# A change to a kernel

A Trainium2 kernel in Tile. Each change is traced through the code before it is run; then its result is given, and at the end why.

## The inputs

From the reference program:

~~~python
kernel_name = 'mk_gnn_resnorm_d1_gnn_r8_5393a1'
~~~

The reference program's inputs, by name, type and shape:

~~~text
x: float32 [6250, 128]
src: int32 [206250]
dst: int32 [206250]
edge_attr_32: float32 [206250, 32]
edge_attr_32_n2: float32 [206250, 32]
edge_weight: float32 [206250]
L0_gnn_rad_W1: float32 [32, 128]
L0_gnn_rad_b1: float32 [128]
L0_gnn_rad_W2: float32 [128, 128]
L0_gnn_rad_b2: float32 [128]
L0_gnn_sph_W1: float32 [32, 128]
L0_gnn_sph_b1: float32 [128]
L0_gnn_sph_W2: float32 [128, 128]
L0_gnn_sph_b2: float32 [128]
L0_gnn_Wq: float32 [128, 128]
L0_gnn_Wk: float32 [128, 128]
L0_gnn_Wv: float32 [128, 128]
~~~

## The kernel

This version passes the check below.

~~~python
import math
from contextlib import ExitStack
import numpy as np
import concourse.bass as bass
import concourse.tile as tile
from concourse import mybir
from concourse.bass import ds
from concourse.masks import make_identity
from concourse._compat import with_exitstack
F32 = mybir.dt.float32
BF16 = mybir.dt.bfloat16
U8 = mybir.dt.uint8
I32 = mybir.dt.int32
AF = mybir.ActivationFunctionType
OP = mybir.AluOpType
AX = mybir.AxisListType
PSUM = bass.MemoryType.PSUM
DRAM = bass.MemoryType.DRAM
SP = mybir.EngineType.SP
ACT = mybir.EngineType.Activation
WAIT = mybir.DependencyInfo(mybir.DependencyClass.Sync, mybir.DependencyReason.DATA)
P = 128
N = 6250
D = 128
HEADS = 8
HD = D // HEADS
R = 32
E = 206250
GT = 16
QT = 4
NQ = GT // QT
NG = math.ceil(E / (P * GT))
NT = NG * GT
EG = P * GT
EQ = P * QT
QUADS = math.ceil(E / EQ)
PAIRS = math.ceil(NG / 2)
NB = math.ceil(N / P)
NBC = 7
ROWS = (NB + 1) * P
W = 32
LB = 4
ROW_BYTES = 2 * D * 4
XQ = 8
SOON = 24
MSGS = 10
ACTS = 8
RING = 16
XU = 4
WRITE_LAG = 3
READY_LAG = 2
MAGIC = float(0x5f3759df)
CHECK = 20
XL = 3
X_FREE = 2
X_OLD = 10
FEATS_OLD = 5
NEIGHBORS = 16.0
EPS = 1e-5
SCALE = 1.0 / (math.sqrt(HD) * NEIGHBORS)
@with_exitstack
def gnn_kernel(ctx, tc, x, src, dst, weight, edges, rad_W1, rad_b1, rad_W2, rad_b2,
               sph_W1, sph_b1, sph_W2, sph_b2, Wq, Wk, Wv, out):
    nc = tc.nc
    const = ctx.enter_context(tc.tile_pool(name="const", bufs=1))
    dram = ctx.enter_context(tc.tile_pool(name="dram", bufs=1, space=DRAM))
    kv_tab = dram.tile([NB * P, 2 * D], F32, name="kv_tab")
    rel_lin = dram.tile([2, PAIRS, GT, P], BF16, name="rel_lin")
    rel_pair = dram.tile([PAIRS, NQ, NQ, 2, EQ], BF16, name="rel_pair")
    acc = dram.tile([ROWS, D], F32, name="acc")
    wkv = const.tile([P, 2 * D], F32, name="wkv")
    wq = const.tile([P, D], F32, name="wq")
    dst_i = const.tile([P, NT], I32, name="dst_i")
    src_i = const.tile([P, NT], I32, name="src_i")
    src_x = const.tile([P, math.ceil(XQ / NQ) * GT], I32, name="src_x")
    src_s = const.tile([P, SOON * QT], I32, name="src_s")
    scale = const.tile([P, NT], F32, name="scale")
    w1 = const.tile([P, D], F32, name="w1")
    w2 = const.tile([P, 2, D], F32, name="w2")
    b1 = const.tile([P, 2], F32, name="b1")
    b2 = const.tile([P, 2], F32, name="b2")
    bsum = const.tile([P, 1], F32, name="bsum")
    brow = const.tile([P, QT, D], BF16, name="brow")
    onesb = const.tile([P, P], BF16, name="onesb")
    ident = const.tile([P, P], F32, name="ident")
    col = const.tile([P, P], F32, name="col")
    row = const.tile([P, 1], F32, name="row")
    roww = const.tile([P, 1], F32, name="roww")
    ones = const.tile([P, P], F32, name="ones")
    eps = const.tile([P, 1], F32, name="eps")
    rel = const.tile([P, NT], F32, name="rel")
    gb_i = const.tile([1, NG], I32, name="gb_i")
    off = const.tile([P, NG, NQ], F32, name="off")
    rowq = const.tile([P, NG], F32, name="rowq")
    rowp = const.tile([P, NG], F32, name="rowp")
    gb = const.tile([P, NG], F32, name="gb")
    step = const.tile([P, NG - 1], F32, name="step")
    ends = const.tile([P, 8], F32, name="ends")
    general = const.tile([1, 1], I32, name="general")
    gp = ctx.enter_context(tc.tile_pool(name="group", bufs=2))
    ep = ctx.enter_context(tc.tile_pool(name="edge", bufs=2))
    acts = [ep.tile([P, EQ], F32, name=f"act_{n}", bufs=1) for n in range(ACTS)]
    aux = ctx.enter_context(tc.tile_pool(name="aux", bufs=1, space=PSUM))
    side = aux.tile([P, QT * P], F32, name="side")
    colp, rowwp = side[:, :P], side[:, P:P + 1]
    alphas = side[:, P + 1:P + 1 + QT * HEADS].rearrange("p (t h) -> p t h", h=HEADS)
    def quad_of(name, bufs, width=D):
        return ep.tile([P, QT, width], F32, name=name, bufs=bufs)
    def gather(o, table, index):
        return nc.gpsimd.indirect_dma_start(
            out=o, out_offset=None, in_=table,
            in_offset=bass.IndirectOffsetOnAxis(ap=index, axis=0))
    order = [g * NQ + j for g in range(NG) for j in (0, 2, 1, 3) if g * NQ + j < QUADS]
    kv_sems = [tc.alloc_semaphore(f"kv_{n}") for n in range(RING + 1)]
    kv_count = [0] * (RING + 1)
    kv_done = {}
    r_of = {}
    feats_of, relb_of, act_of, kv_of, hot_of, hotT_of, x_of, q_of, msg_of = ({} for _ in range(9))
    po_of, part_of, to_of, tot_of, xT_of, y0_of, kq_of, pick_of, pq_of, pw_of = ({} for _ in range(10))
    def gathers(q, *marks):
        kv = quad_of("kv", RING, 2 * D)
        at = len(kv_done) % RING
        for t in range(QT):
            last = (q, t) == (order[-1], QT - 1)
            n = RING if last else at
            index = src_s if q < SOON else src_i
            o = gather(kv[:, t, :], kv_tab, index[:, q * QT + t:q * QT + t + 1])
            tc.no_tile_sem_insts.add(o.ins.name)
            tc.add_to_no_dep_group("kv_last" if last else f"kv_{q}", o.ins)
            o.then_inc(kv_sems[n], 16)
            kv_count[n] += 16
            if t < len(marks) and marks[t] is not None:
                tc.add_manual_dep(o.ins, marks[t].ins.name, WAIT, reason="no gather ahead of TensorE")
        kv_of[q] = kv
        kv_done[q] = kv_sems[at], kv_count[at]
    def pair_of(u):
        return range(2 * u, min(2 * u + 2, NG))
    def load_feats(u, mark=None):
        pair = pair_of(u)
        feats = gp.tile([P, 2, EG // 2], F32, name="feats")
        for g in pair:
            feats_of[g] = feats[:, g - pair[0], :]
        o = nc.sync.dma_start(feats[:, :len(pair), :],
                              edges[pair[0]:pair[-1] + 1].rearrange("g p e -> p g e"))
        if mark is not None:
            tc.add_manual_dep(o.ins, mark.ins.name, WAIT, reason="one signal of TensorE a quad")
    def quads_in(g):
        return min(NQ, QUADS - g * NQ)
    def load_rel(u, pool, bufs):
        pair = pair_of(u)
        n = len(pair) * EQ
        relb = pool.tile([P, 2 * EQ], BF16, name="relb", bufs=bufs)
        for g in pair:
            relb_of[g] = relb[:, (g - pair[0]) * EQ:(g - pair[0] + 1) * EQ]
        r = rel_pair[u].rearrange("j n h e -> (j n) (h e)")[:, :n]
        nc.sync.dma_start(relb[:, :n], r[:, None, :].to_broadcast([NQ * NQ, W // NQ, n]))
    made = []
    def pick(g):
        n = quads_in(g)
        pick_of[g] = gp.tile([P, NQ, W], F32, name="pick")
        nc.vector.tensor_tensor(
            pick_of[g][:, :n, :], colp[:, None, :W].to_broadcast([P, n, W]),
            off[:, g, :n, None].to_broadcast([P, n, W]), op=OP.is_equal)
    def turn_q(g, pt):
        n = quads_in(g)
        o = nc.tensor.matmul(pt[:, :n * W], x_of[g], pick_of[g][:, :n, :], start=True, stop=True)
        for m in made:
            tc.declare_no_dep(o.ins, m.ins, reason="VectorE has read it")
        xT_of[g] = gp.tile([P, P], F32, name="xT")
        return lambda: nc.scalar.activation(xT_of[g][:, :n * W], pt[:, :n * W], AF.Copy)
    def make_q(g, pt):
        n = quads_in(g) * W
        nc.tensor.matmul(pt[:n, :D], xT_of[g][:, :n], wq, start=True, stop=True)
        q_of[g] = gp.tile([P, D], F32, name="q")
        return lambda: nc.scalar.activation(q_of[g][:n, :], pt[:n, :D], AF.Copy, scale=SCALE)
    def one_hots_T(g):
        hotT_of[g] = gp.tile([P, EQ], F32, name="hotT")
        nc.vector.tensor_tensor(hotT_of[g], relb_of[g], rowwp.to_broadcast([P, EQ]),
                                op=OP.is_equal)
    def one_hots(g):
        hot_of[g] = gp.tile([P, GT, W], F32, name="hot", bufs=3)
        nc.vector.tensor_tensor(
            hot_of[g], rel[:, g * GT:(g + 1) * GT, None].to_broadcast([P, GT, W]),
            colp[:, None, :W].to_broadcast([P, GT, W]), op=OP.is_equal)
    def rows_from(table, at):
        return table.bitcast(U8).rearrange("n b -> (n b)")[ds(at, P * D * 4)].rearrange(
            "(p b) -> p b", p=P)
    def load_x(g, mark=None):
        if g not in r_of:
            n = min(XU, NG - g)
            rows = nc.values_load_multi_w_load_instructions(
                gb_i[:1, g:g + n], engines=(SP,), min_val=0, max_val=(N - P) * D * 4,
                skip_runtime_bounds_check_because="the table is clamped to it")[1]
            r_of.update(zip(range(g, g + n), rows))
        x_of[g] = gp.tile([P, D], F32, name="x", bufs=XL + 4)
        o = nc.sync.dma_start(x_of[g].bitcast(U8), rows_from(x, r_of[g]))
        if mark is not None:
            tc.add_manual_dep(o.ins, mark.ins.name, WAIT, reason="one signal of TensorE a quad")
    manual = ctx.enter_context(ExitStack())
    manual.enter_context(tc.manual_schedule())
    nc.sync.dma_start(src_x, src[:, :math.ceil(XQ / NQ) * GT])
    nc.scalar.dma_start(wkv[:, :D], Wk)
    nc.scalar.dma_start(wkv[:, D:], Wv)
    nc.scalar.dma_start(wq, Wq)
    make_identity(nc, ident)
    nc.gpsimd.iota(col, pattern=[[1, P]], base=0, channel_multiplier=0,
                   allow_small_or_imprecise_dtypes=True)
    nc.gpsimd.iota(row, pattern=[[1, 1]], base=0, channel_multiplier=1,
                   allow_small_or_imprecise_dtypes=True)
    nc.vector.memset(ones, 1.0)
    nc.vector.memset(eps, EPS)
    lit = const.tile([P, 1], F32, name="lit")
    nc.scalar.activation(lit, eps, AF.Silu)
    nc.vector.memset(ends, 0.0)
    nc.vector.memset(onesb, 1.0)
    with tc.tile_pool(name="nodes", bufs=1) as nodes, \
            tc.tile_pool(name="nodes_ps", bufs=2, space=PSUM) as nps:
        chunks = [(c, min(QT, NB - c)) for c in range(0, NB, QT)]
        quads_x = order[:XQ]
        xs_of, mark_of = {}, {}
        smalls = []
        for i, (w, b, bb) in enumerate(((rad_W2, rad_b1, rad_b2), (sph_W2, sph_b1, sph_b2))):
            smalls += [(w2[:, i, :], w), (b1[:, i:i + 1], b[:, None]), (b2[:, i:i + 1], bb[:, None])]
        for i, w in enumerate((rad_W1, sph_W1, rad_W1, sph_W1)):
            smalls.append((w1[i * R:(i + 1) * R, :], w))
        def load_nodes(k):
            c, n = chunks[k]
            xs = acts[k % ACTS].rearrange("p (t d) -> p t d", d=D)
            xs_of[k] = xs
            full = min(n, N // P - c)
            if full > 0:
                nc.sync.dma_start(xs[:, :full, :],
                                  x[c * P:(c + full) * P, :].rearrange("(p n) d -> p n d", p=P))
            if full < n:
                nc.vector.memset(xs[:, full, :], 0.0)
                nc.sync.dma_start(xs[:N - (c + full) * P, full, :], x[(c + full) * P:, :])
        def gather_x(q, mark=None):
            xs_of[q, "x"] = xs = quad_of("msg", MSGS)
            for t in range(QT):
                o = gather(xs[:, t, :], x, src_x[:, q * QT + t:q * QT + t + 1])
                if mark is not None:
                    tc.add_manual_dep(o.ins, mark.ins.name, WAIT, reason="TensorE is in time")
        def turn(k, n):
            pt = nps.tile([P, QT, P], F32, name="pt", bufs=3)
            for i in range(n):
                nc.tensor.transpose(pt[:, i, :], xs_of[k][:, i, :], ident)
            xT_of[k] = nodes.tile([P, QT, P], F32, name="xT", bufs=4)
            nc.scalar.activation(xT_of[k][:, :n, :], pt[:, :n, :], AF.Copy)
        def k_and_v(k, n):
            kvs = quad_of("kv", RING, 2 * D)
            for h in range(0, n, 2):
                m = min(2, n - h)
                pk = nps.tile([P, 2, 2 * D], F32, name="pk", bufs=3)
                for i in range(m):
                    mark_of[k] = nc.tensor.matmul(pk[:, i, :], xT_of[k][:, h + i, :], wkv,
                                                  start=True, stop=True)
                nc.vector.tensor_copy(kvs[:, h:h + m, :], pk[:, :m, :])
            return kvs
        def store(k, kvs):
            c, n = chunks[k]
            nc.sync.dma_start(kv_tab[c * P:(c + n) * P, :].rearrange("(p n) d -> p n d", p=P),
                              kvs[:, :n, :])
        qbs = []
        relT = nodes.tile([P, math.ceil(NT / P), P], BF16, name="relT")
        df = rel[:1, :NG * NQ]
        b_in = nodes.tile([P, 2, D], F32, name="b_in")
        b_left = nodes.tile([P, D], F32, name="b_left")
        b_part = nodes.tile([P, D], BF16, name="b_part")
        b_all = nodes.tile([P, D], F32, name="b_all")
        b_row = nodes.tile([P, 3], F32, name="b_row")
        for i, b in enumerate((rad_b2, sph_b2)):
            smalls.append((b_in[:, i, :], b[None, :].to_broadcast([P, D])))
        def bias_rows():
            nc.vector.tensor_tensor(b_left, b_in[:, 0, :], b_in[:, 1, :], op=OP.add)
            for i in range(3):
                nc.vector.tensor_copy(b_part, b_left)
                nc.vector.tensor_scalar(b_row[:, i:i + 1], roww, float(i), None, op0=OP.is_equal)
                if i == 0:
                    nc.vector.tensor_scalar(b_all, b_part, b_row[:, 0:1], None, op0=OP.mult)
                else:
                    nc.vector.scalar_tensor_tensor(b_all, b_part, b_row[:, i:i + 1], b_all,
                                                   op0=OP.mult, op1=OP.add)
                if i < 2:
                    nc.vector.tensor_tensor(b_left, b_left, b_part, op=OP.subtract)
            nc.vector.tensor_copy(brow, b_all[:, None, :].to_broadcast([P, QT, D]))
        def firsts():
            nc.vector.tensor_copy(df, dst_i[:1, ::QT])
        def starts():
            pq = nps.tile([P, NG * NQ], F32, name="pb", bufs=1)
            nc.tensor.matmul(pq, ones[:1, :], df, start=True, stop=True)
            nc.vector.tensor_scalar(pq, pq, float(N - W), 0.0, op0=OP.min, op1=OP.max)
            qbs.append(pq.rearrange("p (g j) -> p g j", j=NQ))
        def receivers(part):
            g = slice(part * NG // 4, (part + 1) * NG // 4)
            t = slice(g.start * GT, g.stop * GT)
            relv, dstv = (v[:, t].rearrange("p (g j t) -> p g j t", j=NQ, t=QT) for v in (rel, dst_i))
            nc.vector.tensor_tensor(
                relv, dstv, qbs[0][:, g, :, None].to_broadcast([P, g.stop - g.start, NQ, QT]),
                op=OP.subtract)
        def tables():
            qb = qbs[0]
            nc.vector.tensor_scalar(gb, qb[:, :, 0], float(N - P), None, op0=OP.min)
            nc.vector.tensor_scalar(gb_i, gb[:1], float(D * 4), None, op0=OP.mult)
            load_x(0)
            for j in range(NQ):
                b = slice(j * W, (j + 1) * W)
                nc.vector.tensor_scalar(roww[b, :], row[b, :], float(j * W), None, op0=OP.subtract)
                nc.vector.tensor_tensor(rowq[b], qb[b, :, j], gb[b], op=OP.subtract)
            nc.vector.tensor_scalar(rowq, rowq, roww, None, op0=OP.add)
            nc.vector.scalar_tensor_tensor(off, gb[:, :, None].to_broadcast([P, NG, NQ]), row, qb,
                                           op0=OP.add, op1=OP.subtract)
            nc.vector.tensor_copy(rowwp, roww)
            nc.vector.tensor_copy(colp, col)
        def steps():
            nc.vector.tensor_tensor(step, gb[:, 1:], gb[:, :NG - 1], op=OP.subtract)
            nc.vector.tensor_scalar(rowp[:, 1:], step, -1.0, row, op0=OP.mult, op1=OP.add)
            nc.vector.memset(rowp[:, :1], -1.0)
        def turn_rel(t):
            n = min(P, NT - t)
            pt = nps.tile([P, QT, P], F32, name="pt", bufs=3)
            nc.tensor.transpose(pt[:n, 0, :], rel[:, t:t + n], ident)
            nc.scalar.activation(relT[:n, t // P, :], pt[:n, 0, :], AF.Copy)
        def store_rel(c, d):
            ends_at = [min(d, (NG + 1 - h) // 2) for h in range(2)]
            for u in range(c, min(c + NQ, d)):
                for h, e in enumerate(ends_at):
                    p, n = u % NQ * 2 * GT + h * GT, len(range(u, e, NQ))
                    nc.sync.dma_start(
                        rel_lin[h, u:e:NQ].rearrange("n m e -> m n e"),
                        relT[p:p + GT, u // NQ:u // NQ + n, :])
            for h, e in enumerate(ends_at):
                r = rel_lin[h].rearrange("u (j t) e -> (u j) (t e)", t=QT)
                m = e - (e - c) % NQ
                for x, y in ((c, m), (m, e)):
                    if x < y:
                        nc.sync.dma_start(
                            rel_pair[x:y, :, :, h, :].rearrange("u j n e -> (u j) n e"),
                            r[x * NQ:y * NQ, None, :].to_broadcast([(y - x) * NQ, NQ, EQ]))
        def first_rel():
            turn_rel(0)
            store_rel(0, 1)
        AHEAD = RING - 2
        beside = {3: [firsts], 4: [starts], 5: [lambda: receivers(0)], 6: [tables],
                  7: [first_rel], 11: [steps]}
        q0 = []
        def first_q(f):
            q0.append(nps.tile([P, NG * NQ], F32, name="pb", bufs=1)[:, :P])
            f(0, q0[-1])()
        n = len(chunks)
        beside.update({n + 1: [lambda: pick(0)], n + 2: [lambda: first_q(turn_q), lambda: one_hots_T(0)],
                       n + 3: [lambda: one_hots(0)], n + 4: [lambda: first_q(make_q)], n + 5: [bias_rows]})
        for part in range(1, 4):
            beside.setdefault(7 + part, []).append(lambda part=part: receivers(part))
        behind = {2 * j: quads_x[j + X_FREE] for j in range(XQ - X_FREE)}
        for q in quads_x[:X_FREE]:
            gather_x(q)
        warm = nps.tile([P, NG * NQ], F32, name="pb", bufs=1)
        for _ in range(12):
            nc.tensor.transpose(warm[:, :P], ident, ident)
        for k in range(8):
            load_nodes(k)
            if k == 5:
                nc.sync.dma_start(dst_i, dst)
        work = [(k, n) for k, (c, n) in enumerate(chunks)] + [((q, "x"), QT) for q in quads_x]
        turn(*work[0])
        turn(*work[1])
        for i, (k, n) in enumerate(work):
            if i + 2 < len(work):
                turn(*work[i + 2])
            kvs = k_and_v(k, n)
            for o, w in smalls[i:i + 1]:
                nc.scalar.dma_start(o, w)
            if i in behind:
                gather_x(behind[i], mark_of[k])
            if i >= len(chunks):
                kv_of[k[0]] = kvs
                a, b = ((j - len(chunks)) * (math.ceil(NT / P) - 1) // XQ for j in (i, i + 1))
                for t in range(a + 1, b + 1):
                    turn_rel(t * P)
                for f in beside.get(i, []):
                    f()
                continue
            store(k, kvs)
            if k + 8 < len(chunks):
                load_nodes(k + 8)
            if k == 4:
                nc.sync.dma_start(src_s, src[:, :SOON * QT])
            for f in beside.get(k, []):
                f()
            if i == len(chunks) - 1:
                load_rel(0, gp, 1)
                load_feats(0)
                for g in range(1, XL):
                    load_x(g)
                load_feats(1)
                nc.sync.dma_start(scale, weight)
                nc.sync.dma_start(src_i, src)
        for n, q in enumerate(order[XQ:AHEAD - 1]):
            gathers(q, mark_of[quads_x[n + 2 + (n > 1)], "x"] if n else None)
        nc.vector.tensor_tensor(bsum, b2[:, 0:1], b2[:, 1:2], op=OP.add)
        store_rel(1, PAIRS)
    with tc.tile_pool(name="ps", bufs=1, space=PSUM) as pp, tc.tile_pool(name="loop", bufs=1) as lp:
        turns = [side[:, n * P:(n + 1) * P] for n in (2, 3)]
        def next_part():
            turns.append(turns.pop(0))
            return turns[-1]
        def hidden_of(q, i):
            g, j = divmod(q, NQ)
            r0, c0 = 2 * R * (j // 2) + i * R, EQ * (j % 2)
            act_of[q, i] = pp.tile([P, EQ], F32, name="ph", bufs=3)
            return nc.tensor.matmul(act_of[q, i], w1[r0:r0 + R, :],
                                    feats_of[g][r0:r0 + R, c0:c0 + EQ], start=True, stop=True)
        def biases(q):
            f = (q % NQ ^ 1) * W
            pw = pp.tile([P, EQ], F32, name="pw", bufs=2)
            nc.tensor.matmul(pw, onesb[f:f + 3, :], brow[f:f + 3].rearrange("p t d -> p (t d)"),
                             start=True, stop=False)
            pw_of[q] = pw.rearrange("p (t d) -> p t d", d=D)
        def q_at_edges(q):
            g, j = divmod(q, NQ)
            b = slice(j * W, (j + 1) * W)
            pq_of[q] = pp.tile([P, QT, D], F32, name="pq")
            made.clear()
            for t in range(QT):
                if t == QT // 2:
                    biases(q)
                o = nc.tensor.matmul(pq_of[q][:, t, :], hotT_of[g][b, t * P:(t + 1) * P],
                                     q_of[g][b, :], start=True, stop=True)
                made.append(o)
            return o
        def after(o, mark, reason="one signal of TensorE a quad"):
            tc.add_manual_dep(o.ins, mark.ins.name, WAIT, reason=reason)
        def first_layers(q):
            return [hidden_of(q, i) for i in range(2)][-1]
        silu_by = []
        def silus(q, mark, between=None):
            for i in range(2):
                act = acts[len(silu_by) % ACTS]
                o = nc.scalar.activation(act, act_of[q, i], AF.Silu, bias=b1[:, i:i + 1])
                if len(silu_by) >= ACTS:
                    tc.declare_no_dep(o.ins, silu_by[-ACTS].ins, reason="TensorE has read it")
                silu_by.append(o)
                if i == 0:
                    after(o, mark)
                act_of[q, i] = act
                if i == 0 and between:
                    between()
        def weigh(q):
            pw = pw_of[q]
            for t in range(QT):
                for i in range(2):
                    o = nc.tensor.matmul(pw[:, t, :], act_of[q, i][:, t * P:(t + 1) * P], w2[:, i, :],
                                         start=False, stop=(t == QT - 1 and i == 1))
                if t == QT // 2 - 1:
                    half = o
            return half, o
        def multiply(q, mark=None, t=slice(0, QT)):
            if t.start == 0:
                kq_of[q] = quad_of("kq", 3)
            waits = [(f"kv_{q}", kv_done[q])] if t.start == 0 and q in kv_done else []
            if q == order[-1] and t.stop == QT:
                waits.append(("kv_last", (kv_sems[RING], kv_count[RING])))
            for group, done in waits:
                o = nc.vector.wait_ge(*done)
                tc.declare_fence(o.ins, group=group)
            o = nc.vector.tensor_tensor(kq_of[q][:, t, :], pq_of[q][:, t, :], kv_of[q][:, t, :D],
                                        op=OP.mult)
            if mark is not None:
                after(o, mark)
        def scores(q, t=slice(0, QT), weighted=True):
            n = t.stop - t.start
            m = kq_of[q][:, t, :]
            nc.vector.tensor_tensor(m, pw_of[q][:, t, :], m, op=OP.mult)
            alpha = alphas[:, t, :]
            nc.vector.tensor_reduce(alpha, m.rearrange("p t (h e) -> p t h e", e=HD), AX.X, OP.add)
            if not weighted:
                return alpha
            nc.vector.tensor_tensor(
                alpha, alpha,
                scale[:, q * QT + t.start:q * QT + t.stop, None].to_broadcast([P, n, HEADS]),
                op=OP.mult)
            return alpha
        def messages(q, alpha, t=slice(0, QT)):
            if t.start == 0:
                msg_of[q] = quad_of("msg", MSGS)
            nc.vector.tensor_tensor(
                msg_of[q][:, t, :].rearrange("p t (h e) -> p t h e", e=HD),
                kv_of[q][:, t, D:].rearrange("p t (h e) -> p t h e", e=HD),
                alpha[:, :, :, None].to_broadcast([P, t.stop - t.start, HEADS, HD]), op=OP.mult)
        def sum_quads(g, t, j=None):
            if g not in po_of:
                po_of[g] = pp.tile([P, D], F32, name="po")
            for j in range(NQ) if j is None else (j,):
                o = nc.tensor.matmul(po_of[g][j * W:(j + 1) * W, :], hot_of[g][:, j * QT + t, :],
                                     msg_of[g * NQ + j][:, t, :], start=(t == 0), stop=(t == QT - 1))
            return o
        def wide_one_hots(q):
            t = slice(q * QT, (q + 1) * QT)
            d = gp.tile([P, QT], F32, name="d", bufs=NQ)
            nc.vector.tensor_copy(d, dst_i[:, t])
            nc.vector.tensor_scalar(d, d, gb[:, q // NQ:q // NQ + 1], None, op0=OP.subtract)
            hot_of[q, "wide"] = lp.tile([P, QT, P], F32, name="hots", bufs=3)
            nc.vector.tensor_tensor(hot_of[q, "wide"], d[:, :, None].to_broadcast([P, QT, P]),
                                    colp[:, None, :].to_broadcast([P, QT, P]), op=OP.is_equal)
        def weigh_wide(q):
            for t in range(QT):
                hot = hot_of[q, "wide"][:, t, :]
                nc.scalar.activation(hot, hot, AF.Identity, scale=scale[:, q * QT + t:q * QT + t + 1],
                                     bias=ends[:, 7:8])
        def sum_wide(q, t, start=False, stop=False):
            nc.tensor.matmul(po_of[q // NQ], hot_of[q, "wide"][:, t, :], msg_of[q][:, t, :],
                             start=start, stop=stop)
        def place(g):
            to = to_of[g] = gp.tile([P, 2, P], F32, name="to" if g < NG - 2 else f"to_{NG - g}",
                                    bufs=2 if g < NG - 2 else 1)
            if g < NG - 1:
                nc.vector.tensor_scalar(to[:, 0, :], colp, rowq[:, g:g + 1], None, op0=OP.is_equal)
            nc.vector.tensor_scalar(to[:, 1, :], colp, rowp[:, g:g + 1], None, op0=OP.is_equal)
        def part_sums(g):
            n = quads_in(g) * W
            part_of[g] = gp.tile([P, D], F32, name="part")
            nc.scalar.activation(part_of[g][:n, :], po_of[g][:n, :], AF.Copy)
        def sum_group(g, bank=None, whole=False):
            n, part, to = quads_in(g) * W, part_of[g], to_of[g]
            ph = pp.tile([P, EQ], F32, name=bank, bufs=3) if bank else next_part()
            nc.tensor.matmul(ph[:, :D], to[:n, 0, :], part[:n, :], start=True, stop=(g == 0))
            if g:
                nc.tensor.matmul(ph[:, :D], to[:, 1, :], tot_of[g - 1], start=False, stop=True)
            tot_of[g] = gp.tile([P, D], F32, name="tot")
            copy = lambda: nc.scalar.activation(tot_of[g], ph[:, :D], AF.Copy)
            return (copy, ph) if whole else copy
        def first_of(g):
            return max(g - (g - (NG - LB)) % LB, 0)
        def y0(g):
            return y0_of[first_of(g)][0][:, g - first_of(g), :]
        def moments(g, total, added=None):
            first = first_of(g)
            if g == first:
                y0_of[g] = (lp.tile([P, LB, D], F32, name="y0", bufs=3), gp.tile([P, LB, 2], F32, name="mv"))
            y, mv = y0_of[first]
            k = g - first
            if added is None:
                nc.vector.tensor_tensor(y[:, k, :], total, x_of[g], op=OP.add)
            st = gp.tile([P, 6], F32, name="st")
            nc.vector.bn_stats(st, y[:, k, :] if added is None else added)
            nc.vector.bn_aggr(mv[:, k, :], st)
        def shifts(a, b, rs):
            first, n = first_of(a), b - a
            shift = gp.tile([P, LB], F32, name="shift")
            nc.vector.scalar_tensor_tensor(shift[:, :n], y0_of[first][1][:, a - first:b - first, 0],
                                           -1.0, rs[:, :n], op0=OP.mult, op1=OP.mult)
            return shift
        def scaled(g, rs, shift, slot, total=None):
            y = y0_of[first_of(g)][0][:, g - first_of(g), :]
            nc.scalar.activation(y, y if total is None else total, AF.Identity, scale=rs, bias=shift)
            written.append((g, y, slot))
        root_steps = []
        def inverse_roots(a, b):
            n = b - a
            v, rs, h = (gp.tile([P, LB], F32, name=name) for name in ("v", "rs", "h"))
            v, r, h = v[:, :n], rs[:, :n], h[:, :n]
            def begin(i):
                nc.vector.tensor_scalar(v, y0_of[a][1][:, :n, 1], EPS, None, op0=OP.add)
                nc.vector.tensor_scalar(r.bitcast(I32), v.bitcast(I32), -0.5, MAGIC, op0=OP.mult, op1=OP.add)
            def newton(i):
                nc.vector.tensor_tensor(h, r, r, op=OP.mult)
                nc.vector.scalar_tensor_tensor(h, h, -0.5, v, op0=OP.mult, op1=OP.mult)
                nc.vector.scalar_tensor_tensor(r, h, 1.5, r, op0=OP.add, op1=OP.mult)
            def end(i):
                newton(i)
                shift = shifts(a, b, rs)
                for g in range(a, b):
                    ready.append((g, rs[:, g - a:g - a + 1], shift[:, g - a:g - a + 1]))
                ready_at.append(min(i + READY_LAG, (NG - 1) * NQ - 2))
            root_steps.extend((begin, newton, newton, end))
        def statistics(g):
            moments(g, tot_of[g])
            if g < NG - LB and first_of(g + 1) > g:
                inverse_roots(first_of(g), g + 1)
        def write_rows(n=1, slot=None):
            for _ in range(min(n, len(written))):
                if slot is not None and slot < written[0][2] + WRITE_LAG:
                    return
                g, y, _ = written.pop(0)
                nc.sync.dma_start(rows_from(out, r_of.pop(g)), y.bitcast(U8))
        def outside(o, values, low, high):
            lo = gp.tile([values.shape[0], 2], F32, name="lo", bufs=2)
            nc.vector.tensor_reduce(lo[:, 0:1], values, AX.X, OP.min)
            nc.vector.tensor_reduce(lo[:, 1:2], values, AX.X, OP.max)
            nc.vector.tensor_scalar(lo[:, 0:1], lo[:, 0:1], float(low), None, op0=OP.is_lt)
            nc.vector.scalar_tensor_tensor(o, lo[:, 1:2], float(high), lo[:, 0:1],
                                           op0=OP.is_gt, op1=OP.add)
        checks = [lambda: outside(ends[:, 0:1], rel, 0, W - 1),
                  lambda: outside(ends[:, 1:2], rowq, 0, P - 1),
                  lambda: outside(ends[:, 2:3], step, 0, P),
                  lambda: outside(ends[:, 3:4], gb[:, :1], 0, 0),
                  lambda: outside(ends[:, 4:5], gb[:, NG - 1:], N - P, N - P)]
        def verdict():
            pe = pp.tile([P, D], F32, name="po")
            nc.tensor.matmul(pe[:1, :8], ones[:, :1], ends, start=True, stop=True)
            found = gp.tile([1, 1], F32, name="found")
            nc.vector.tensor_reduce(found, pe[:1, :8], AX.X, OP.add)
            nc.vector.tensor_scalar(general, found, 0.0, None, op0=OP.is_gt)
        written, ready, ready_at = [], [], []
        load_rel(1, lp, 2)
        silus(order[0], first_layers(order[0]))
        pick(1)
        q_at_edges(order[0])
        mark = first_layers(order[1])
        silus(order[1], mark)
        silus(order[2], first_layers(order[2]))
        gathers(order[AHEAD - 1], mark)
        multiply(order[0])
        weighed = weigh(order[0])
        mark = weighed[1]
        seen = [mark] * X_OLD
        for g in range(NG - 1):
            for slot, j in enumerate((0, 2, 1, 3)):
                q = g * NQ + j
                i = g * NQ + slot
                turned, past, last = None, seen[-X_OLD], seen[-1]
                if slot == 0 and g == CHECK + len(checks) + 1:
                    verdict()
                if slot == 0:
                    turned = turn_q(g + 1, next_part())
                if slot == 1 and 2 <= g:
                    turned = sum_group(g - 2)
                if slot == 2:
                    turned = make_q(g + 1, next_part())
                if 1 <= g:
                    for t in ((), (0, 1), (2,), (3,))[slot]:
                        mark = sum_quads(g - 1, t)
                (half, whole), begun = weighed, first_layers(order[i + 3])
                mark = q_at_edges(order[i + 1])
                seen.append(mark)
                weighed = weigh(order[i + 1])
                def copies():
                    if turned:
                        turned()
                    if 1 <= g and slot == 3:
                        part_sums(g - 1)
                silus(order[i + 3], mark, copies)
                if ready and ready_at[-1] <= i:
                    scaled(*ready.pop(0), i)
                if i + AHEAD < len(order):
                    gathers(order[i + AHEAD], last, half, whole, begun)
                multiply(order[i + 1], mark)
                messages(q, scores(q))
                if slot == 0:
                    if g + XL < NG:
                        load_x(g + XL, past)
                if slot == 1 and g % 2 == 0 and 2 <= g and g + 2 < NG:
                    load_feats((g + 2) // 2, seen[-FEATS_OLD])
                if slot == 2 and g % 2 == 1 and g + 3 < NG:
                    load_rel((g + 3) // 2, lp, 2)
                if slot == 0 and 1 <= g:
                    one_hots(g)
                if slot == 1:
                    one_hots_T(g + 1)
                    if g + 2 < NG:
                        pick(g + 2)
                if slot == (2 if g < NG - 2 else 0) and 1 <= g:
                    place(g - 1)
                if slot == 1:
                    write_rows(1, i)
                for _ in range(min(len(root_steps), 1 if g < NG - 2 else 2)):
                    root_steps.pop(0)(i)
                if slot == (3 if g < NG - 2 else 2):
                    if 2 <= g:
                        statistics(g - 2)
                if slot == 3:
                    if CHECK <= g < CHECK + len(checks):
                        checks[g - CHECK]()
                if g == NG - 4 and slot == 0:
                    place(NG - 2)
                if g == NG - 4 and slot == 1:
                    wide_one_hots(order[-1])
                if g == NG - 4 and slot == 3:
                    place(NG - 1)
                if g == NG - 3 and slot in (0, 2):
                    wide_one_hots(order[slot // 2 - 3])
                if g == NG - 2 and slot == 0:
                    n = nc.values_load(general, min_val=0, max_val=1)
                if g == NG - 3 and slot in (1, 3):
                    weigh_wide(order[slot // 2 - 3])
                if g == NG - 2 and slot == 1:
                    weigh_wide(order[-1])
        g, (a, b, c) = NG - 1, order[-3:]
        mark = q_at_edges(b)
        weigh(b)
        while ready:
            scaled(*ready.pop(0), 0)
        sd = gp.tile([P, LB], F32, name="sd")
        rs = gp.tile([P, LB], F32, name="rs")
        def roots(a, b):
            i, j = a - (NG - LB), b - (NG - LB)
            nc.scalar.activation(sd[:, i:j], y0_of[NG - LB][1][:, i:j, 1], AF.Sqrt, bias=eps)
        def inverses(a, b):
            i, j = a - (NG - LB), b - (NG - LB)
            nc.vector.reciprocal(rs[:, i:j], sd[:, i:j])
        def normalized(g, engine, total):
            i, y = g - (NG - LB), y0(g)
            engine.tensor_scalar(y, total, y0_of[NG - LB][1][:, i, 0:1], rs[:, i:i + 1],
                                 op0=OP.subtract, op1=OP.mult)
            return y
        def sum_added(g, bank):
            ph = bank[:, D:2 * D]
            nc.tensor.matmul(ph, ident, x_of[g], start=True, stop=False)
            nc.tensor.matmul(ph, to_of[g][:, 0, :], part_of[g], start=False, stop=False)
            nc.tensor.matmul(ph, to_of[g][:, 1, :], tot_of[g - 1], start=False, stop=True)
            return ph
        def scaled_and_sent(g, total):
            i = g - (NG - LB)
            inverses(g, g + 1)
            shift = shifts(g, g + 1, rs[:, i:i + 1])
            scaled(g, rs[:, i:i + 1], shift[:, 0:1], 0, total)
            write_rows(1)
        first, second = slice(0, QT - 1), slice(QT - 1, QT)
        roots(g - 3, g - 2)
        write_rows(len(written))
        messages(a, scores(a, weighted=False))
        multiply(b, mark)
        mark = q_at_edges(c)
        turned, bank = sum_group(g - 2, "ph", True)
        y2 = sum_added(g - 2, bank)
        for t in range(QT):
            sum_quads(g - 1, t)
        turned()
        part_sums(g - 1)
        scaled_and_sent(g - 3, None)
        weigh(c)
        turned, bank = sum_group(g - 1, "ph", True)
        y1 = sum_added(g - 1, bank)
        messages(b, scores(b, weighted=False))
        po_of[g] = pp.tile([P, D], F32, name="po")
        nc.tensor.matmul(po_of[g], ident, x_of[g], start=True, stop=False)
        for q in (a, b):
            for t in range(QT):
                sum_wide(q, t)
        moments(g - 2, None, added=y2)
        roots(g - 2, g - 1)
        turned()
        nc.tensor.matmul(po_of[g], to_of[g][:, 1, :], tot_of[g - 1], start=False, stop=False)
        multiply(c, mark, first)
        scaled_and_sent(g - 2, y2)
        alpha = scores(c, first, weighted=False)
        moments(g - 1, None, added=y1)
        roots(g - 1, g)
        messages(c, alpha, first)
        for t in range(QT - 1):
            sum_wide(c, t)
        multiply(c, None, second)
        scaled_and_sent(g - 1, y1)
        messages(c, scores(c, second, weighted=False), second)
        sum_wide(c, QT - 1, stop=True)
        moments(g, None, added=po_of[g])
        roots(g, g + 1)
        inverses(g, g + 1)
        normalized(g, nc.vector, po_of[g])
        nc.sync.dma_start(out[N - P:, :], y0(g))
        assert not written and not ready
    manual.close()
    def scatter_add(index, values):
        nc.gpsimd.indirect_dma_start(out=acc, out_offset=bass.IndirectOffsetOnAxis(ap=index, axis=0),
                                     in_=values, in_offset=None, compute_op=OP.add)
    def general_group(g):
        with tc.tile_pool(name="lg", bufs=1) as lg, tc.tile_pool(name="lb", bufs=1) as lb, \
                tc.tile_pool(name="lps", bufs=1, space=PSUM) as pp:
            feats = lg.tile([P, EG // 2], F32, name="feats_l")
            nc.sync.dma_start(feats, edges[ds(g, 1)].rearrange("o p e -> (o p) e"))
            cols = ds(g * GT, GT)
            src_g = lg.tile([P, GT], I32, name="src_g")
            nc.vector.tensor_copy(src_g, src_i[:, cols])
            dst_g = lg.tile([P, GT], I32, name="dst_g")
            nc.vector.tensor_copy(dst_g, dst_i[:, cols])
            dstf_g = lg.tile([P, GT], F32, name="dstf_g")
            nc.vector.tensor_copy(dstf_g, dst_g)
            scale_g = lg.tile([P, GT], F32, name="scale_g")
            nc.vector.tensor_copy(scale_g, scale[:, cols])
            for j in range(NQ):
                kv = lb.tile([P, QT, 2 * D], F32, name="kv_l")
                qe = lb.tile([P, QT, D], F32, name="qe_l")
                xe = lb.tile([P, QT, D], F32, name="xe_l")
                for t in range(j * QT, (j + 1) * QT):
                    gather(kv[:, t % QT, :], kv_tab, src_g[:, t:t + 1])
                    gather(xe[:, t % QT, :], x, dst_g[:, t:t + 1])
                px = pp.tile([P, QT, P], F32, name="px_l")
                for t in range(QT):
                    nc.tensor.transpose(px[:, t, :], xe[:, t, :], ident)
                nc.vector.tensor_copy(xe, px)
                pq = pp.tile([P, QT, D], F32, name="pq_l")
                for t in range(QT):
                    nc.tensor.matmul(pq[:, t, :], xe[:, t, :], wq, start=True, stop=True)
                nc.vector.tensor_scalar(qe, pq, SCALE, None, op0=OP.mult)
                r0, c0 = 2 * R * (j // 2), EQ * (j % 2)
                act = lb.tile([P, 2, EQ], F32, name="act_l")
                for i in range(2):
                    ph = pp.tile([P, EQ], F32, name="ph_l")
                    r = slice(r0 + i * R, r0 + (i + 1) * R)
                    nc.tensor.matmul(ph, w1[r, :], feats[r, c0:c0 + EQ], start=True, stop=True)
                    nc.scalar.activation(act[:, i, :], ph, AF.Silu, bias=b1[:, i:i + 1])
                pt = pp.tile([P, EQ], F32, name="pt_l")
                for i in range(2):
                    nc.tensor.matmul(pt, w2[:, i, :], act[:, i, :], start=(i == 0), stop=(i == 1))
                wt = act[:, 0, :]
                nc.vector.tensor_scalar(wt, pt, bsum, None, op0=OP.add)
                pw = pp.tile([P, QT, D], F32, name="pw_l")
                for t in range(QT):
                    nc.tensor.transpose(pw[:, t, :], wt[:, t * P:(t + 1) * P], ident)
                m = qe
                nc.vector.tensor_tensor(m, qe, kv[:, :, :D], op=OP.mult)
                nc.vector.tensor_tensor(m, m, pw, op=OP.mult)
                alpha = lb.tile([P, QT, HEADS], F32, name="alpha_l")
                nc.vector.tensor_reduce(alpha, m.rearrange("p t (h e) -> p t h e", e=HD), AX.X, OP.add)
                nc.vector.tensor_tensor(
                    alpha, alpha,
                    scale_g[:, j * QT:(j + 1) * QT, None].to_broadcast([P, QT, HEADS]), op=OP.mult)
                msg = xe
                nc.vector.tensor_tensor(
                    msg.rearrange("p t (h e) -> p t h e", e=HD),
                    kv[:, :, D:].rearrange("p t (h e) -> p t h e", e=HD),
                    alpha[:, :, :, None].to_broadcast([P, QT, HEADS, HD]), op=OP.mult)
                for t in range(QT):
                    d = dstf_g[:, j * QT + t:j * QT + t + 1]
                    pd = pp.tile([P, P], F32, name="pd")
                    nc.tensor.transpose(pd, d.to_broadcast([P, P]), ident)
                    same = lb.tile([P, P], F32, name="same")
                    nc.vector.tensor_scalar(same, pd, d, None, op0=OP.is_equal)
                    earlier = lb.tile([P, P], F32, name="earlier")
                    nc.vector.tensor_tensor(earlier, same, before, op=OP.mult)
                    to = lb.tile([P, 4], F32, name="to")
                    nc.vector.tensor_reduce(to[:, 0:1], earlier, AX.X, OP.max)
                    nc.vector.tensor_tensor(to[:, 1:2], spare, d, op=OP.subtract)
                    nc.vector.tensor_tensor(to[:, 2:3], to[:, 1:2], to[:, 0:1], op=OP.mult)
                    to_i = lb.tile([P, 1], I32, name="to_i")
                    nc.vector.tensor_tensor(to_i, to[:, 2:3], d, op=OP.add)
                    ps = pp.tile([P, D], F32, name="ps_l")
                    nc.tensor.matmul(ps, same, msg[:, t, :], start=True, stop=True)
                    part = lb.tile([P, D], F32, name="part_l")
                    nc.scalar.activation(part, ps, AF.Copy)
                    scatter_add(to_i, part)
    def general_rows(r):
        with tc.tile_pool(name="ln", bufs=1) as lp:
            a = lp.tile([P, D], F32, name="a")
            nc.sync.dma_start(a, acc[ds(r, P), :])
            st = lp.tile([P, 6], F32, name="st_l")
            nc.vector.bn_stats(st, a)
            mv = lp.tile([P, 2], F32, name="mv_l")
            nc.vector.bn_aggr(mv, st)
            sd = lp.tile([P, 1], F32, name="sd_l")
            nc.scalar.activation(sd, mv[:, 1:2], AF.Sqrt, bias=eps)
            rs = lp.tile([P, 1], F32, name="rs_l")
            nc.vector.reciprocal(rs, sd)
            y = lp.tile([P, D], F32, name="y_l")
            nc.vector.tensor_scalar(y, a, mv[:, 0:1], rs, op0=OP.subtract, op1=OP.mult)
            nc.sync.dma_start(out[ds(r, P), :], y)
    with tc.If(n == 0, preferred_fallthrough_block=False) as held:
        pass
    with held.Else():
        before = const.tile([P, P], F32, name="before")
        nc.vector.tensor_scalar(before, col, row, None, op0=OP.is_lt)
        spare = const.tile([P, 1], F32, name="spare")
        nc.vector.tensor_scalar(spare, row, float(NB * P), None, op0=OP.add)
        nc.sync.dma_start(acc[:N, :], x)
        with tc.For_i(0, NG, 1) as g:
            general_group(g)
        with tc.For_i(0, N - P, P) as r:
            general_rows(r)
        general_rows(N - P)
_WEIGHTS = ["rad_W1", "rad_b1", "rad_W2", "rad_b2", "sph_W1", "sph_b1", "sph_W2", "sph_b2",
            "Wq", "Wk", "Wv"]
def _columns(v, mode):
    return np.pad(np.asarray(v), (0, NT * P - E), mode=mode).reshape(NT, P).T
def _features(*both):
    halves = [np.pad(np.asarray(v), ((0, NT * P - E), (0, 0))).reshape(NG, 2, EG // 2, R)
              for v in both]
    return np.stack(halves, axis=2).transpose(0, 1, 2, 4, 3).reshape(NG, P, EG // 2)
def kernel(**inputs):
    import concourse.bacc as bacc
    from concourse.bass_utils import run_bass_kernel_spmd
    given = {
        "x": inputs["x"],
        "src": _columns(inputs["src"], "edge"),
        "dst": _columns(inputs["dst"], "edge"),
        "weight": _columns(inputs["edge_weight"], "constant"),
        "edges": _features(inputs["edge_attr_32"], inputs["edge_attr_32_n2"]),
        **{w: inputs["L0_gnn_" + w] for w in _WEIGHTS},
    }
    nc = bacc.Bacc("TRN2", target_bir_lowering=False, num_devices=1)
    arrays, args = {}, []
    for name, v in given.items():
        v = np.ascontiguousarray(v)
        arrays[f"in_{name}"] = v
        args.append(nc.dram_tensor(f"in_{name}", v.shape, mybir.dt.from_np(v.dtype),
                                   kind="ExternalInput").ap())
    out = nc.dram_tensor("out_0", (N, D), F32, kind="ExternalOutput").ap()
    with tile.TileContext(nc) as tc:
        gnn_kernel(tc, *args, out)
    return run_bass_kernel_spmd(nc, [arrays], core_ids=[0]).results[0]["out_0"]
~~~

## The check

Each version is built for the chip and then run in the instruction-level simulator with its race detector on. The run must end, and the outputs must be finite and agree with the reference within bounds. A version can fail by a data race, a semaphore race, a deadlock, NaN or inf, wrong values, a read of memory that it has not written, or a refusal by the build. The simulator fills memory that was never written with NaN and refuses most reads of bytes that still belong to an earlier tile. Tile gives a tile its slot at its first write; tiles of one tag take their slots in the order in which the code first writes them, while other ready work may be reordered; a deadlock over slots is found when the kernel is built.

## Change 1, to the kernel above

~~~diff
--- before.py
+++ after.py
@@ -103,7 +103,7 @@
     aux = ctx.enter_context(tc.tile_pool(name="aux", bufs=1, space=PSUM))
     side = aux.tile([P, QT * P], F32, name="side")
     colp, rowwp = side[:, :P], side[:, P:P + 1]
-    alphas = side[:, P + 1:P + 1 + QT * HEADS].rearrange("p (t h) -> p t h", h=HEADS)
+    alphas = side[:, 2 * P:2 * P + QT * HEADS].rearrange("p (t h) -> p t h", h=HEADS)
     def quad_of(name, bufs, width=D):
         return ep.tile([P, QT, width], F32, name=name, bufs=bufs)
     def gather(o, table, index):
@@ -154,7 +154,6 @@
             relb_of[g] = relb[:, (g - pair[0]) * EQ:(g - pair[0] + 1) * EQ]
         r = rel_pair[u].rearrange("j n h e -> (j n) (h e)")[:, :n]
         nc.sync.dma_start(relb[:, :n], r[:, None, :].to_broadcast([NQ * NQ, W // NQ, n]))
-    made = []
     def pick(g):
         n = quads_in(g)
         pick_of[g] = gp.tile([P, NQ, W], F32, name="pick")
@@ -163,9 +162,7 @@
             off[:, g, :n, None].to_broadcast([P, n, W]), op=OP.is_equal)
     def turn_q(g, pt):
         n = quads_in(g)
-        o = nc.tensor.matmul(pt[:, :n * W], x_of[g], pick_of[g][:, :n, :], start=True, stop=True)
-        for m in made:
-            tc.declare_no_dep(o.ins, m.ins, reason="VectorE has read it")
+        nc.tensor.matmul(pt[:, :n * W], x_of[g], pick_of[g][:, :n, :], start=True, stop=True)
         xT_of[g] = gp.tile([P, P], F32, name="xT")
         return lambda: nc.scalar.activation(xT_of[g][:, :n * W], pt[:, :n * W], AF.Copy)
     def make_q(g, pt):
@@ -400,10 +397,7 @@
         nc.vector.tensor_tensor(bsum, b2[:, 0:1], b2[:, 1:2], op=OP.add)
         store_rel(1, PAIRS)
     with tc.tile_pool(name="ps", bufs=1, space=PSUM) as pp, tc.tile_pool(name="loop", bufs=1) as lp:
-        turns = [side[:, n * P:(n + 1) * P] for n in (2, 3)]
-        def next_part():
-            turns.append(turns.pop(0))
-            return turns[-1]
+        sums = pp.tile([P, QT, D], F32, name="po")
         def hidden_of(q, i):
             g, j = divmod(q, NQ)
             r0, c0 = 2 * R * (j // 2) + i * R, EQ * (j % 2)
@@ -420,13 +414,11 @@
             g, j = divmod(q, NQ)
             b = slice(j * W, (j + 1) * W)
             pq_of[q] = pp.tile([P, QT, D], F32, name="pq")
-            made.clear()
             for t in range(QT):
                 if t == QT // 2:
                     biases(q)
                 o = nc.tensor.matmul(pq_of[q][:, t, :], hotT_of[g][b, t * P:(t + 1) * P],
                                      q_of[g][b, :], start=True, stop=True)
-                made.append(o)
             return o
         def after(o, mark, reason="one signal of TensorE a quad"):
             tc.add_manual_dep(o.ins, mark.ins.name, WAIT, reason=reason)
@@ -489,7 +481,7 @@
                 alpha[:, :, :, None].to_broadcast([P, t.stop - t.start, HEADS, HD]), op=OP.mult)
         def sum_quads(g, t, j=None):
             if g not in po_of:
-                po_of[g] = pp.tile([P, D], F32, name="po")
+                po_of[g] = sums[:, 0, :]
             for j in range(NQ) if j is None else (j,):
                 o = nc.tensor.matmul(po_of[g][j * W:(j + 1) * W, :], hot_of[g][:, j * QT + t, :],
                                      msg_of[g * NQ + j][:, t, :], start=(t == 0), stop=(t == QT - 1))
@@ -522,7 +514,7 @@
             nc.scalar.activation(part_of[g][:n, :], po_of[g][:n, :], AF.Copy)
         def sum_group(g, bank=None, whole=False):
             n, part, to = quads_in(g) * W, part_of[g], to_of[g]
-            ph = pp.tile([P, EQ], F32, name=bank, bufs=3) if bank else next_part()
+            ph = pp.tile([P, EQ], F32, name=bank, bufs=3) if bank else sums[:, 3, :]
             nc.tensor.matmul(ph[:, :D], to[:n, 0, :], part[:n, :], start=True, stop=(g == 0))
             if g:
                 nc.tensor.matmul(ph[:, :D], to[:, 1, :], tot_of[g - 1], start=False, stop=True)
@@ -596,7 +588,7 @@
                   lambda: outside(ends[:, 3:4], gb[:, :1], 0, 0),
                   lambda: outside(ends[:, 4:5], gb[:, NG - 1:], N - P, N - P)]
         def verdict():
-            pe = pp.tile([P, D], F32, name="po")
+            pe = sums[:, 0, :]
             nc.tensor.matmul(pe[:1, :8], ones[:, :1], ends, start=True, stop=True)
             found = gp.tile([1, 1], F32, name="found")
             nc.vector.tensor_reduce(found, pe[:1, :8], AX.X, OP.add)
@@ -618,28 +610,31 @@
             for slot, j in enumerate((0, 2, 1, 3)):
                 q = g * NQ + j
                 i = g * NQ + slot
-                turned, past, last = None, seen[-X_OLD], seen[-1]
+                turned, past, last = [], seen[-X_OLD], seen[-1]
                 if slot == 0 and g == CHECK + len(checks) + 1:
                     verdict()
-                if slot == 0:
-                    turned = turn_q(g + 1, next_part())
-                if slot == 1 and 2 <= g:
-                    turned = sum_group(g - 2)
-                if slot == 2:
-                    turned = make_q(g + 1, next_part())
-                if 1 <= g:
-                    for t in ((), (0, 1), (2,), (3,))[slot]:
-                        mark = sum_quads(g - 1, t)
                 (half, whole), begun = weighed, first_layers(order[i + 3])
                 mark = q_at_edges(order[i + 1])
                 seen.append(mark)
+                if slot == 0 and 2 <= g:
+                    turned.append(sum_group(g - 2))
+                if slot == (2 if g == 0 else 0):
+                    turned.append(make_q(g + 1, sums[:, 2, :]))
+                if slot == (3 if g == 0 else 0) and g + 2 < NG:
+                    turned.append(turn_q(g + 2, sums[:, 1, :]))
+                if slot == 0 and g == 0:
+                    turned.append(turn_q(1, sums[:, 1, :]))
+                if 1 <= g:
+                    for t in ((), (0, 1), (2,), (3,))[slot]:
+                        sum_quads(g - 1, t)
                 weighed = weigh(order[i + 1])
                 def copies():
-                    if turned:
-                        turned()
+                    for copy in turned:
+                        copy()
                     if 1 <= g and slot == 3:
                         part_sums(g - 1)
-                silus(order[i + 3], mark, copies)
+                silus(order[i + 3], mark)
+                copies()
                 if ready and ready_at[-1] <= i:
                     scaled(*ready.pop(0), i)
                 if i + AHEAD < len(order):
@@ -657,8 +652,12 @@
                     one_hots(g)
                 if slot == 1:
                     one_hots_T(g + 1)
-                    if g + 2 < NG:
-                        pick(g + 2)
+                    if g == 0:
+                        pick(2)
+                    elif g + 3 < NG:
+                        pick(g + 3)
+                if slot == 3 and g == 0:
+                    pick(3)
                 if slot == (2 if g < NG - 2 else 0) and 1 <= g:
                     place(g - 1)
                 if slot == 1:
@@ -732,7 +731,7 @@
         turned, bank = sum_group(g - 1, "ph", True)
         y1 = sum_added(g - 1, bank)
         messages(b, scores(b, weighted=False))
-        po_of[g] = pp.tile([P, D], F32, name="po")
+        po_of[g] = sums[:, 0, :]
         nc.tensor.matmul(po_of[g], ident, x_of[g], start=True, stop=False)
         for q in (a, b):
             for t in range(QT):
~~~

### Trace

1. Hunks in order.
- a. `alphas` moves in `side` from columns 129..160 to 256..287.
- b. `made`, its `declare_no_dep` loop in `turn_q`, its `clear` and `append` are removed.
- c. `turns`/`next_part` are removed. One tile `sums` `[P, QT, D]` fp32, tag "po", pool `ps`, is added.
- d. `sum_quads`, `verdict` and the final `po_of[g]` use `sums[:, 0, :]`; `sum_group` without a bank uses `sums[:, 3, :]`.
- e. Loop: `sum_group(g - 2)` moves from slot 1 to slot 0. `make_q(g + 1)` goes to `sums[:, 2, :]` at slot 0 (slot 2 for g = 0). `turn_q(g + 2)` goes to `sums[:, 1, :]` at slot 0 (slot 3 for g = 0, plus `turn_q(1)` at slot 0). All of these and `sum_quads` now follow `q_at_edges`. `copies()` follows both silus.
- f. `pick` runs one group further ahead.

2. Counts. NG = ceil(206250/2048) = 101. QUADS = ceil(206250/512) = 403, so group 100 has 3 quads and `len(order)` = 403. The loop runs g = 0..99.

3. PSUM space. `sums` is 512 × 4 = 2048 bytes, one bank. Banks: side 1, ph 3, pw 2, pq 1, po 1, total 8. `alphas` ends at column 288 of 512, and `turns` no longer occupies 256..511. Both fit.

4. Does a `start=True` clear the bits of an open group in the `sums` bank? The Trainium skill, "PSUM — Partial Sum Buffer", states that such a matmul clears the written-bits of the whole bank on the quadrants it writes, so an open group then overwrites instead of adding.
- For g ≥ 1 the order is: slot 0 `sum_group` (start and stop adjacent), `make_q`, `turn_q`; slot 1 t = 0, 1; slot 2 t = 2; slot 3 t = 3 with stop. The `sum_quads` group opens at slot 1 and closes at slot 3, with no other writer of `sums` between.
- Its four j starts write partitions `j * W` to `(j + 1) * W`, separate quadrants.
- At g = 0 the slot 2 and slot 3 matmuls meet no open group, because of `if 1 <= g`.
- `verdict` at g = 26, slot 0, writes `sums[:1, 0, :8]` after `part_sums(24)` (g = 25, slot 3) and before t = 0 of group 25.
- Tail: `sum_group(..., "ph", True)` and `sum_added` use ph banks. The final group opens with `matmul(po_of[g], ident, x_of[g], start=True` after `part_sums(g - 1)`, and nothing else starts in `sums` before its stop.
- The same skill states that matmuls start and complete in program order, so accumulation stays intact.

5. Engine pairs in the `sums` bank. TensorE writes, ScalarE copies, and VectorE reads `pe` and, in the tail, the final `po_of[g]`, all inside one tile. The diff adds no `declare_no_dep` on them, so Tile's same-bank tracking within a tensor orders each pair. The slot 0 copies must end before t = 0 at slot 1. `part_sums` must end before the next slot 0 matmuls. Every such edge points backwards in program order, so no cycle forms.

6. `sum_group(g - 2)` at slot 0 of g reads three things.
- `part_of[g-2]`: written at g−1, slot 3. Ready.
- `tot_of[g-3]`: copied at g−1, slot 0. Ready.
- `to_of[g-2]`: `place(g - 1)` runs at slot 2 of the trip before. For g = 99 that is `to_of[97]`; at g = 98, `g < NG - 2` = 98 < 99 holds, so slot 2 places it. Tag "to" has 2 slots: `place(k)` runs at trip k+1 slot 2 and reuses the slot of k−2, which was read at trip k slot 0. At g = 99 slot 0 `place(98)` reuses the slot of 96, read at g = 98.

7. `tot` has 2 slots. `tot[g-2]` reuses the slot of `tot[g-4]`, last read by `sum_group(g-3)` in trip g−1 and by `statistics` in trip g−2. The last is `sum_group(97)`, and the tail's `sum_group(98)` finds `tot_of[97]`.

8. `pick` and `turn_q` pairing.
- `pick(1)` is before the loop and is read at g = 0 slot 0.
- `pick(2)` is at slot 1 and is read at slot 3.
- `pick(3)` is at g = 0 slot 3, later in the body than `turn_q(2)`, and is read at g = 1 slot 0.
- `pick(g + 3)` is at slot 1 and is read at g+1 slot 0. The last is g = 97, `pick(100)`, read by `turn_q(100)` at g = 98; at g = 99 `g + 2 < NG` fails.
- With 2 slots, each pick reuses a slot whose reader is already issued. `pick(100)` writes `:3` and `turn_q` reads `:n` with n = 3.

9. `x_of[g + 2]` at slot 0 of g. `load_x(g + XL)` at slot 0 of g−1 loads g+2. `x_of[1]` and `x_of[2]` come from the prologue's `range(1, XL)`. The DMA-to-matmul edge is an ordinary tile dependency; `after`-style marks only add waits. The tag has 7 slots and its lifetime is unchanged.

10. `xT`, 2 slots. xT1 is copied at g = 0 slot 0 and read at slot 2. xT2 is copied at slot 3 and read by `make_q(2)` at g = 1 slot 0. xT3 is copied at g = 1 slot 0 into xT1's slot, whose reader has been issued. The lambdas look up `xT_of[g]` with their own argument g, so each copy hits the right tile. xT100 is written `[:, :96]` and `make_q(100)` reads `:96`.

11. `q`, 2 slots. `q_of[g+1]` is copied at slot 0 of g and first read at slot 3 by `q_at_edges(order[i + 1])`. It reuses the slot of q[g−1]. That tile's last read is at trip g−1 slot 2, for quad 3 of that group. At g = 0, q1 is copied in slot 2, before slot 3 reads it. Every read of `sums[:, 1]`, `[:, 2]` and `[:, 3]` covers only the rows and columns its matmul wrote.

12. Removed `declare_no_dep`. It only dropped edges from `turn_q` to the pq matmuls, so removing it keeps more edges. TensorE no longer writes `side` in the loop; only VectorE touches it there.

13. The kept waiver `declare_no_dep(o.ins, silu_by[-ACTS].ins)` skips the write-after-write on an `acts` tile, eight silus apart. The matmuls of `weigh` read that tile between the two writes, and the write-after-read edge on them remains. Silu of `order[i+3]` reuses the tile of `order[i-1]`, weighed two slots earlier. That chain orders the writes, and `after(o, mark)` is unchanged.

14. kv waits. `multiply` still has `wait_ge(*done)` and the fence, and the semaphore counts are untouched. The gather of `order[i+14]` reuses the ring slot of `order[i-2]`, whose `messages` ran at i−2. Its marks `last`, `half`, `whole` and `begun` are the same instructions as before. `last` used to come after `sum_quads` of its slot, which waited on msg tiles of group g−1, and now precedes it. Does reuse of `kv_sems[at]` lose its order? `last` is `q_at_edges(order[i])`. It rewrites the single pq slot after `multiply(order[i-1])`, which follows the wait for `order[i-2]` on VectorE's in-order queue. The new increments therefore follow the old wait. For the data, `whole` is `weigh(order[i])`, and `biases(order[i])` reuses the pw slot after `scores(order[i-2])`; the kv tile itself is released through the pool after `messages`. None of these edges depends on `sum_quads`.

15. Weighing. No fault follows from the printed lines. The riskiest new access is the sharing of one bank by four groups. It is closed by `if slot == (2 if g == 0 else 0)` and its neighbours keeping every other start at slot 0, outside the open `sum_quads` group. The forecast is a pass.

Verdict before the run: it passes the check (chance of passing: 80 in 100).

### Result

The version passed the check.

## Why change 1 passed

A near version failed with a data race:

~~~text
PsumBankConflict: PSUM bank conflict (core 0): PE WRITE(side_110) and the earlier DVE READ(side_110) both use PSUM bank 0, partitions 0-31, and nothing orders them: the earlier instruction is DVE instruction #100 and engine PE is only synchronized with DVE instructions through #97.
Prior Instruction I-973 : DVE TensorTensor out=[dt.float32@pick_972_set:[[128, 128], [1, 128]]] in=[dt.float32@side_110_set:[[512, 128], [0, 4], [1, 32]], dt.float32@off_86_set+8:[[404, 128], [1, 4], [0, 32]]] op=AluOpType.is_equal  update:S[DVE_49]+=2
[cut]
~~~

From that version to this one (the hunks that bear on the fault; 7 others are left out):

~~~diff
--- before.py
+++ after.py
@@ -155,41 +155,29 @@
         r = rel_pair[u].rearrange("j n h e -> (j n) (h e)")[:, :n]
         nc.sync.dma_start(relb[:, :n], r[:, None, :].to_broadcast([NQ * NQ, W // NQ, n]))
-    made = []
-    reads = []
-    def small(o, but=None):
-        for r in reads[-3 * QT:]:
-            if r is not but:
-                tc.declare_no_dep(o.ins, r.ins, reason="columns and scores lie beside it")
-        return o
-    picks = {}
     def pick(g):
         n = quads_in(g)
         pick_of[g] = gp.tile([P, NQ, W], F32, name="pick")
-        picks[g] = nc.vector.tensor_tensor(
+        nc.vector.tensor_tensor(
             pick_of[g][:, :n, :], colp[:, None, :W].to_broadcast([P, n, W]),
             off[:, g, :n, None].to_broadcast([P, n, W]), op=OP.is_equal)
-        reads.append(picks[g])
     def turn_q(g, pt):
         n = quads_in(g)
-        o = nc.tensor.matmul(pt[:, :n * W], x_of[g], pick_of[g][:, :n, :], start=True, stop=True)
-        for m in made:
-            tc.declare_no_dep(o.ins, m.ins, reason="VectorE has read it")
-        small(o, picks[g])
+        nc.tensor.matmul(pt[:, :n * W], x_of[g], pick_of[g][:, :n, :], start=True, stop=True)
         xT_of[g] = gp.tile([P, P], F32, name="xT")
         return lambda: nc.scalar.activation(xT_of[g][:, :n * W], pt[:, :n * W], AF.Copy)
     def make_q(g, pt):
         n = quads_in(g) * W
-        small(nc.tensor.matmul(pt[:n, :D], xT_of[g][:, :n], wq, start=True, stop=True))
+        nc.tensor.matmul(pt[:n, :D], xT_of[g][:, :n], wq, start=True, stop=True)
         q_of[g] = gp.tile([P, D], F32, name="q")
         return lambda: nc.scalar.activation(q_of[g][:n, :], pt[:n, :D], AF.Copy, scale=SCALE)
     def one_hots_T(g):
         hotT_of[g] = gp.tile([P, EQ], F32, name="hotT")
-        reads.append(nc.vector.tensor_tensor(hotT_of[g], relb_of[g], rowwp.to_broadcast([P, EQ]),
-                                             op=OP.is_equal))
+        nc.vector.tensor_tensor(hotT_of[g], relb_of[g], rowwp.to_broadcast([P, EQ]),
+                                op=OP.is_equal)
     def one_hots(g):
         hot_of[g] = gp.tile([P, GT, W], F32, name="hot", bufs=3)
-        reads.append(nc.vector.tensor_tensor(
+        nc.vector.tensor_tensor(
             hot_of[g], rel[:, g * GT:(g + 1) * GT, None].to_broadcast([P, GT, W]),
-            colp[:, None, :W].to_broadcast([P, GT, W]), op=OP.is_equal))
+            colp[:, None, :W].to_broadcast([P, GT, W]), op=OP.is_equal)
     def rows_from(table, at):
         return table.bitcast(U8).rearrange("n b -> (n b)")[ds(at, P * D * 4)].rearrange(
@@ -410,8 +398,5 @@
         store_rel(1, PAIRS)
     with tc.tile_pool(name="ps", bufs=1, space=PSUM) as pp, tc.tile_pool(name="loop", bufs=1) as lp:
-        turns = [side[:, n * P:(n + 1) * P] for n in (2, 3)]
-        def next_part():
-            turns.append(turns.pop(0))
-            return turns[-1]
+        sums = pp.tile([P, QT, D], F32, name="po")
         def hidden_of(q, i):
             g, j = divmod(q, NQ)
@@ -532,8 +515,8 @@
         def sum_group(g, bank=None, whole=False):
             n, part, to = quads_in(g) * W, part_of[g], to_of[g]
-            ph = pp.tile([P, EQ], F32, name=bank, bufs=3) if bank else next_part()
-            small(nc.tensor.matmul(ph[:, :D], to[:n, 0, :], part[:n, :], start=True, stop=(g == 0)))
+            ph = pp.tile([P, EQ], F32, name=bank, bufs=3) if bank else sums[:, 3, :]
+            nc.tensor.matmul(ph[:, :D], to[:n, 0, :], part[:n, :], start=True, stop=(g == 0))
             if g:
-                small(nc.tensor.matmul(ph[:, :D], to[:, 1, :], tot_of[g - 1], start=False, stop=True))
+                nc.tensor.matmul(ph[:, :D], to[:, 1, :], tot_of[g - 1], start=False, stop=True)
             tot_of[g] = gp.tile([P, D], F32, name="tot")
             copy = lambda: nc.scalar.activation(tot_of[g], ph[:, :D], AF.Copy)
@@ -628,26 +611,29 @@
                 q = g * NQ + j
                 i = g * NQ + slot
-                turned, past, last = None, seen[-X_OLD], seen[-1]
+                turned, past, last = [], seen[-X_OLD], seen[-1]
                 if slot == 0 and g == CHECK + len(checks) + 1:
                     verdict()
-                if slot == 0:
-                    turned = turn_q(g + 1, next_part())
-                if slot == 1 and 2 <= g:
-                    turned = sum_group(g - 2)
-                if slot == 2:
-                    turned = make_q(g + 1, next_part())
-                if 1 <= g:
-                    for t in ((), (0, 1), (2,), (3,))[slot]:
-                        mark = sum_quads(g - 1, t)
                 (half, whole), begun = weighed, first_layers(order[i + 3])
                 mark = q_at_edges(order[i + 1])
                 seen.append(mark)
+                if slot == 0 and 2 <= g:
+                    turned.append(sum_group(g - 2))
+                if slot == (2 if g == 0 else 0):
+                    turned.append(make_q(g + 1, sums[:, 2, :]))
+                if slot == (3 if g == 0 else 0) and g + 2 < NG:
+                    turned.append(turn_q(g + 2, sums[:, 1, :]))
+                if slot == 0 and g == 0:
+                    turned.append(turn_q(1, sums[:, 1, :]))
+                if 1 <= g:
+                    for t in ((), (0, 1), (2,), (3,))[slot]:
+                        sum_quads(g - 1, t)
                 weighed = weigh(order[i + 1])
                 def copies():
-                    if turned:
-                        turned()
+                    for copy in turned:
+                        copy()
                     if 1 <= g and slot == 3:
                         part_sums(g - 1)
-                silus(order[i + 3], mark, copies)
+                silus(order[i + 3], mark)
+                copies()
                 if ready and ready_at[-1] <= i:
                     scaled(*ready.pop(0), i)
~~~

Two engines must not use one PSUM bank and quadrant unordered, even on disjoint columns. The Trainium skill, "PSUM — Partial Sum Buffer", states this rule and the message enforces it.

The near version kept `turns` inside `side`, the bank whose `colp` VectorE reads. It also waived Tile's edges with `small`: "columns and scores lie beside it". The prior instruction I-973 reads `off_86_set+8`, which is `pick(2)` (2 × `NQ`), issued at g = 0, slot 1. The unordered PE write is likely `make_q(g + 1, next_part())` at slot 2, which `small` waives with no `but`. The original kernel wrote `side` through `next_part()` too, but it waived no edge to a VectorE read, so Tile ordered those pairs.

This version has no `small`. It sends those matmuls to `sums = pp.tile([P, QT, D], F32, name="po")`, so only VectorE touches `side` in the loop.

The new risk is a `start=True` clearing the written-bits of the open `sum_quads` group in `sums`. For g ≥ 1 that group spans slots 1 to 3, while `make_q(g + 1, sums[:, 2, :])`, `turn_q(g + 2, sums[:, 1, :])` and `sum_group(g - 2)` start at slot 0. At g = 0, `if 1 <= g` leaves no group open. The chip: not run.

The trace in hindsight. The forecast was right. Step 4 (no start inside the open group) decided it, with steps 5 and 12 (no waiver on `sums`, no TensorE write to `side` in the loop).

One false phrase, in step 15: "keeping every other start at slot 0". At g = 0, `make_q(1)` starts at slot 2 and `turn_q(2)` at slot 3; `if 1 <= g` closes that, as step 4 said.

Step 5 rested on Tile's same-bank ordering, which is not in the printed kernel. The pass settles it for the simulator, along with the `kv_sems` reuse of step 14.

To carry over. When several matmul outputs are packed into one PSUM bank, check that no `start=True` lands between the start and stop of another group on the same quadrants. Check also that no `declare_no_dep` drops an edge between two engines in that bank, since disjoint columns do not protect them.
